# A change to a kernel

A Trainium2 kernel in Tile for eight cores. Each change is traced through the code before it is run; then its result is given, and at the end why.

## The kernel

This version passes the check below. Lines that stand in the diff are not repeated here, as marked.

~~~python
# ... lines 1 to 4 stand in the diff
BF = mybir.dt.bfloat16
F32 = mybir.dt.float32
U32 = mybir.dt.uint32
AF = mybir.ActivationFunctionType
OP = mybir.AluOpType
NC = 8
S = 64
HALF = 2.0 ** -0.5
EARLY = 16
# ... lines 14 to 28 stand in the diff
            ap = ins[key].rearrange(pat, **kw)
            t = pl.tile(list(ap.shape), BF, name=name)
            q.dma_start(out=t[:], in_=ap)
            setattr(self, name, t)
        self.rows = pl.tile([12, 128], BF, name="rows")
        self.crow = pl.tile([2, 256], BF, name="crow")
        self.brow = pl.tile([128, 1024], BF, name="brow")
# ... lines 36 to 61 stand in the diff
        w(nc.sync, "Wm", "L2_cond_weight_matrix", "(m p) n -> p m n", p=128)
        w(nc.sync, "Wx", "L3_cond_Wx", "(m p) n -> p m n", p=128)
        nc.sync.dma_start(out=Wh[:], in_=ins["L3_cond_Wh"].rearrange("(m p) n -> p m n", p=128))
    def load_x(self, xin, t0):
        for b in range(2):
            self.nc.sync.dma_start(out=xin[S * b:S * b + S, :], in_=self.ins["x"][b, bass.ds(t0, S), :])
    def consts(self):
        nc, pw = self.nc, self.pl
        self.ident = ident = pw.tile([128, 128], F32, name="ident")
        nc.gpsimd.memset(ident[:], 1.0)
        nc.gpsimd.affine_select(out=ident[:], in_=ident[:], pattern=[[-1, 128]], compare_op=OP.is_equal, fill=0.0, base=0, channel_multiplier=1)
        nc.vector.tensor_copy(self.ident_bf[:], ident[:])
        warm = pw.tile([1, 2], F32, name="warm")
        nc.vector.memset(warm[:], 0.0)
        nc.scalar.activation(warm[:], warm[:], AF.Sigmoid)
    def consts2(self):
        nc, pw, ident = self.nc, self.pl, self.ident
        self.mask = mask = pw.tile([128, 8], F32, name="mask")
        nc.gpsimd.memset(mask[:], 1.0)
        nc.gpsimd.affine_select(out=mask[:], in_=mask[:], pattern=[[-16, 8]], compare_op=OP.is_ge, fill=0.0, base=0, channel_multiplier=1)
        nc.gpsimd.affine_select(out=mask[:], in_=mask[:], pattern=[[16, 8]], compare_op=OP.is_ge, fill=0.0, base=15, channel_multiplier=-1)
        self.ones = pw.tile([128, 128], BF, name="ones")
        nc.vector.memset(self.ones[:], 1.0)
        self.bsel = bsel = pw.tile([2, 128], F32, name="bsel")
        nc.gpsimd.memset(bsel[:], 1.0)
        nc.gpsimd.affine_select(out=bsel[:], in_=bsel[:], pattern=[[1, 128]], compare_op=OP.is_ge, fill=0.0, base=0, channel_multiplier=-S)
        nc.gpsimd.affine_select(out=bsel[:], in_=bsel[:], pattern=[[-1, 128]], compare_op=OP.is_ge, fill=0.0, base=S - 1, channel_multiplier=S)
        self.iot = pw.tile([128, 2, 8], F32, name="iot")
        nc.gpsimd.iota(self.iot[:], pattern=[[0, 2], [1, 8]], base=0, channel_multiplier=0, allow_small_or_imprecise_dtypes=True)
        self.sel8 = pw.tile([8, 8, 128], BF, name="sel8")
        nc.vector.tensor_copy(self.sel8[:], ident[0:8, 0:8].unsqueeze(2).to_broadcast([8, 8, 128]))
    def columns(self):
        nc, pw, ib, condT = self.nc, self.pw, self.ident_bf, self.condT
        ct = self.ps([128, 64], BF)
        for m in range(2):
            nc.tensor.transpose(ct[:, 24 + 2 * m:26 + 2 * m], self.crow[:, 128 * m:128 * m + 128], ib[0:2, 0:2])
        nc.tensor.transpose(ct[:, 0:12], self.rows[:], ib[0:12, 0:12])
        nc.vector.tensor_copy(condT[:], ct[:, 24:28].rearrange("p (m b) -> p m b", m=2))
        self.cols = pw.tile([128, 12], F32, name="cols")
        nc.vector.tensor_copy(self.cols[:], ct[:, 0:12])
    def c(self, k, i, n=1):
        return self.cols[:, self.col[k] + i:self.col[k] + i + n]
    def keys(self):
        nc, pw, condT = self.nc, self.pw, self.condT
        self.Kd = pw.tile([128, 2, 2, 16], BF, name="Kd")
        self.Vd = pw.tile([128, 2, 2, 16], BF, name="Vd")
        nc.vector.memset(self.Kd[:], 0.0)
        nc.vector.memset(self.Vd[:], 0.0)
        kvp = self.ps([128, 4, 2])
        for j in range(4):
            for m in range(2):
                nc.tensor.matmul(kvp[:, j, :], lhsT=self.Wkv[:, m, 128 * j:128 * j + 128], rhs=condT[:, m, :], start=(m == 0), stop=(m == 1))
        kvd = pw.tile([128, 4, 2], F32, name="kvd")
        off = pw.tile([128, 4], F32, name="off")
        nc.vector.tensor_sub(off[:], self.c("L0_cond_b_kv", 0, 4), self.c("L0_cond_no_op_k", 0, 4))
        nc.vector.tensor_tensor(kvd[:], kvp[:], off[:].unsqueeze(2).to_broadcast([128, 4, 2]), OP.add)
        for m in range(2):
            nc.vector.tensor_tensor(self.Kd[:, :, m, 8 * m:8 * m + 8], self.mask[:].unsqueeze(1).to_broadcast([128, 2, 8]),
                                    kvd[:, m, :].unsqueeze(2).to_broadcast([128, 2, 8]), OP.mult)
        for m in range(2):
            nc.vector.tensor_tensor(self.Vd[:, :, m, 8 * m:8 * m + 8], self.mask[:].unsqueeze(1).to_broadcast([128, 2, 8]),
                                    kvd[:, 2 + m, :].unsqueeze(2).to_broadcast([128, 2, 8]), OP.mult)
        self.v0 = pw.tile([128, 2], BF, name="v0")
        nc.vector.tensor_copy(self.v0[:], self.c("L0_cond_no_op_v", 0, 2))
    def values(self):
        nc, pw = self.nc, self.pw
        Wpr = self.Wpr
        self.PV = pw.tile([16, 2, 256], BF, name="PV")
        pv = self.ps([16, 2, 256])
        for b in range(2):
            for m in range(2):
                nc.tensor.matmul(pv[:, b, :], lhsT=self.Vd[:, b, m, :], rhs=Wpr[:, m, :], start=(m == 0), stop=(m == 1))
        nc.vector.tensor_copy(self.PV[:], pv[:])
        oc = self.ps([128, 2])
        for j in range(2):
            for m in range(2):
                nc.tensor.matmul(oc[:, j:j + 1], lhsT=Wpr[:, m, 128 * j:128 * j + 128], rhs=self.v0[:, m:m + 1], start=(m == 0), stop=(m == 1))
        self.ocol = pw.tile([128, 2], F32, name="ocol")
        nc.vector.tensor_tensor(self.ocol[:], oc[:], self.c("L0_cond_b_proj", 0, 2), OP.add)
    def utter(self):
        nc, pw, pk, condT = self.nc, self.pw, self.pk, self.condT
        up = self.ps([128, 2, 2])
        for j in range(2):
            for m in range(2):
                nc.tensor.matmul(up[:, j, :], lhsT=self.Wp2[:, m, 128 * j:128 * j + 128], rhs=condT[:, m, :], start=(m == 0), stop=(m == 1))
        lt = self.ps([128, 2], BF)
        nc.tensor.transpose(lt[:], self.lrow[:], self.ident_bf[0:2, 0:2])
        lcol = pk.tile([128, 2], F32, name="lcol")
        nc.vector.tensor_copy(lcol[:], lt[:])
        u0 = pk.tile([128, 2, 2], F32, name="u0")
        nc.vector.tensor_tensor(u0[:], up[:], lcol[:].unsqueeze(2).to_broadcast([128, 2, 2]), OP.add)
        ue = pk.tile([128, 2, 2], F32, name="ue")
        nc.scalar.activation(ue[:], u0[:], AF.Erf, scale=HALF)
        self.uT = pw.tile([128, 2, 2], BF, name="uT")
        nc.vector.scalar_tensor_tensor(self.uT[:], ue[:], 1.0, u0[:], OP.add, OP.mult)
    def utter2(self):
        nc, pw = self.nc, self.pw
        cu = self.ps([2, 256])
        for m in range(2):
            nc.tensor.matmul(cu[:], lhsT=self.uT[:, m, :], rhs=self.Wm[:, m, :], start=(m == 0), stop=(m == 1))
        self.cu = pw.tile([2, 256], F32, name="cu")
        nc.vector.tensor_scalar(self.cu[:], cu[:], 0.5, None, OP.mult)
    def router_w(self):
        nc, pw = self.nc, self.pw
        rp = self.ps([128, 2, 16], BF)
        for m in range(2):
            nc.tensor.transpose(rp[:, m, 0:8], self.rtw[:, 128 * m:128 * m + 128], self.ident_bf[0:8, 0:8])
            nc.tensor.transpose(rp[:, m, 8:16], self.rttw[:, 128 * m:128 * m + 128], self.ident_bf[0:8, 0:8])
        self.rT = pw.tile([128, 2, 8], F32, name="rT")
        rtT = pw.tile([128, 2, 8], BF, name="rtT")
        nc.vector.tensor_copy(self.rT[:], rp[:, :, 0:8])
        nc.vector.tensor_copy(rtT[:], rp[:, :, 8:16])
        tp = self.ps([2, 8])
        for m in range(2):
            nc.tensor.matmul(tp[:], lhsT=self.condT[:, m, :], rhs=rtT[:, m, :], start=(m == 0), stop=(m == 1))
        self.tb = pw.tile([2, 8], F32, name="tb")
        nc.vector.tensor_copy(self.tb[:], tp[:])
    def transposed(self, dst, blocks, eng):
        nc = self.nc
        p = self.ps([128, len(blocks), 128], BF)
        for i, blk in enumerate(blocks):
            nc.tensor.transpose(p[:, i, :], blk, self.ident_bf[:])
        if eng is nc.scalar:
            nc.scalar.copy(dst, p[:])
        else:
            eng.tensor_copy(dst, p[:])
    def fill(self, n, rhs):
        w = rhs.shape[-1]
        for _ in range(n):
            self.nc.tensor.matmul(self.junk[:, 8:8 + w], lhsT=self.ident_bf[:], rhs=rhs, start=True, stop=True, skip_group_check=True)
    def up_w(self):
        nc, pw = self.nc, self.pw
        self.s1T = pw.tile([128, 8, 128], BF, name="s1T")
        self.s3T = pw.tile([128, 8, 128], BF, name="s3T")
        self.transposed(self.s1T[:], [self.sw1[:, a, 128 * m:128 * m + 128] for a in range(4) for m in range(2)], nc.scalar)
        self.transposed(self.s3T[:], [self.sw3[:, a, 128 * m:128 * m + 128] for a in range(4) for m in range(2)], nc.vector)
    def up_w2(self):
        nc, pw = self.nc, self.pw
        self.r1T = pw.tile([128, 16, 128], BF, name="r1T")
        for i in range(2):
            self.transposed(self.r1T[:, 8 * i:8 * i + 8], [self.rw1[:, e, 128 * m:128 * m + 128] for e in range(4 * i, 4 * i + 4) for m in range(2)],
                            nc.vector if i else nc.scalar)
    def down_s(self):
        nc, pw = self.nc, self.pw
        self.s2T = pw.tile([128, 4, 256], BF, name="s2T")
        self.transposed(self.s2T[:].rearrange("p a (m d) -> p (a m) d", m=2), [self.sw2[:, m, 128 * a:128 * a + 128] for a in range(4) for m in range(2)], nc.scalar)
        self.r2T = pw.tile([128, 8, 256], BF, name="r2T")
    def down_r(self, i):
        self.transposed(self.r2T[:, 4 * i:4 * i + 4, :].rearrange("h e (a d) -> h (e a) d", a=2),
                        [self.rw2[:, e, a, :] for e in range(4 * i, 4 * i + 4) for a in range(2)], self.nc.vector if i else self.nc.scalar)
    def run(self, xin, xz, x3t, first, xzs):
        nc, pk, ib = self.nc, self.pk, self.ident_bf
        def prep(f, *a):
            if first:
                f(*a)
        prep(self.columns)
        xp = self.ps([128, 2, 128], BF)
        for m in range(2):
            nc.tensor.transpose(xp[:, m, :], xin[:, 128 * m:128 * m + 128], ib[:])
        xTb = pk.tile([128, 2, 128], BF, name="xTb")
        nc.vector.tensor_copy(xTb[:], xp[:])
        prep(self.keys)
        q = self.ps([128, 2, 128])
        for j in range(2):
# ... lines 226 to 242 stand in the diff
                nc.tensor.matmul(a[:, j, S * b:S * b + S], lhsT=self.PV[:, b, 128 * j:128 * j + 128], rhs=w1[:, S * b:S * b + S], start=True, stop=True)
        x1 = pk.tile([128, 2, 128], F32, name="x1")
        x1b = pk.tile([128, 2, 128], BF, name="x1b")
        for j in range(2):
            nc.vector.scalar_tensor_tensor(x1[:, j, :], a[:, j, :], self.ocol[:, j:j + 1], xTb[:, j, :], OP.add, OP.add)
        nc.scalar.copy(x1b[:], x1[:])
        lg = self.ps([128, 8])
# ... lines 250 to 256 stand in the diff
        nc.vector.tensor_add(se[:], s[:], self.rb[:])
        mx = pk.tile([128, 8], F32, name="mx")
        ix = pk.tile([128, 8], U32, name="ix")
        nc.vector.max(mx[:], se[:])
        nc.vector.max_index(ix[:], mx[:], se[:])
        ixf = pk.tile([128, 2], F32, name="ixf")
        nc.vector.tensor_copy(ixf[:], ix[:, 0:2])
        oh = pk.tile([128, 2, 8], F32, name="oh")
        nc.vector.tensor_tensor(oh[:], self.iot[:], ixf[:].unsqueeze(2).to_broadcast([128, 2, 8]), OP.is_equal)
        tk = pk.tile([128, 8], F32, name="tk")
        nc.vector.tensor_add(tk[:], oh[:, 0, :], oh[:, 1, :])
        ssel = pk.tile([128, 8], F32, name="ssel")
        den = pk.tile([128, 4], F32, name="den")
        nc.vector.tensor_mul(ssel[:], s[:], tk[:])
        nc.vector.reduce_sum(den[:, 0:1], ssel[:], mybir.AxisListType.X)
        nc.vector.tensor_scalar(den[:, 1:2], den[:, 0:1], 1e-9, None, OP.add)
        nc.vector.tensor_scalar(den[:, 3:4], den[:, 0:1], 1e-9, None, OP.is_gt)
        nc.vector.reciprocal(den[:, 2:3], den[:, 1:2])
        g1 = pk.tile([128, 8], F32, name="g1")
        g0 = pk.tile([128, 8], F32, name="g0")
        nc.vector.tensor_scalar(g0[:], tk[:], 0.5, None, OP.mult)
# ... lines 278 to 283 stand in the diff
                for m in range(2):
                    nc.tensor.matmul(u[:, e, :], lhsT=getattr(self, w)[:, 2 * e + m, :], rhs=x1b[:, m, :], start=(m == 0), stop=(m == 1))
        sg = pk.tile([128, 4, 128], F32, name="sg")
        nc.scalar.activation(sg[:], u1[:], AF.Sigmoid)
        t1 = pk.tile([128, 4, 128], F32, name="t1")
# ... lines 289 to 295 stand in the diff
            for e in range(4):
                for m in range(2):
                    nc.tensor.matmul(r[:, e, :], lhsT=self.r1T[:, 8 * i + 2 * e + m, :], rhs=x1b[:, m, :], start=(m == 0), stop=(m == 1))
            er = pk.tile([128, 4, 128], F32, name=f"er{i}")
            nc.scalar.activation(er[:], r[:], AF.Erf, scale=HALF)
            g = pk.tile([128, 4, 128], F32, name=f"g{i}")
            nc.vector.scalar_tensor_tensor(g[:], er[:], 1.0, r[:], OP.add, OP.mult)
            gs.append(g)
        cp = self.ps([8, 128])
# ... lines 305 to 312 stand in the diff
            for e in range(4):
                nc.tensor.matmul(cb[:, e, :], lhsT=self.sel8[:, 4 * i + e, :], rhs=combT[:], start=True, stop=True)
            nc.vector.tensor_mul(hr[:, 4 * i:4 * i + 4, :], gs[i][:], cb[:])
        for i in range(2):
            prep(self.down_r, i)
        for j in range(2):
            for e in range(4):
# ... lines 320 to 335 stand in the diff
                j = 2 * gates[i // 2] + i % 2
                nc.tensor.matmul(z[:, i, :], lhsT=self.brow[:, 128 * j:128 * j + 128], rhs=self.ones[:], start=(i == 0), stop=False, skip_group_check=True)
        for m in range(2):
            for j in range(2):
                nc.tensor.matmul(y2[:, j, :], lhsT=self.Wm[:, 2 + m, 128 * j:128 * j + 128], rhs=x2b[:, m, :], start=False, stop=(m == 1), skip_group_check=True)
        prep(self.fill, 3, x2b[:].rearrange("p m n -> p (m n)"))
        x3 = pk.tile([128, 2, 128], F32, name="x3")
        x3b = pk.tile([128, 2, 128], BF, name="x3b")
        nc.vector.tensor_tensor(x3b[:], y2[:], x2[:], OP.add)
        nc.vector.tensor_tensor(x3[:], y2[:], x2[:], OP.add)
        for z, gates in zip(zs, halves):
            for i in range(4):
                j = 2 * gates[i // 2] + i % 2
                for m in range(2):
                    nc.tensor.matmul(z[:, i, :], lhsT=self.Wx[:, m, 128 * j:128 * j + 128], rhs=x3b[:, m, :], start=False, stop=(m == 1), skip_group_check=True)
        for n, d in [(EARLY, xzs), (S, xz)]:
            if d is None:
                continue
            dst = d.rearrange("p (t k b) -> p k b t", k=8, b=2)
# ... lines 355 to 370 stand in the diff
        condT = sb.tile([128, 2, 2], BF, name="condT")
        xza = sb.tile([128, S * 16], BF, name="xza")
        xzs = sb.tile([128, EARLY * 16], BF, name="xzs")
        Cs = sb.tile([128, 4], F32, name="Cs")
        x3a = sb.tile([128, 256], F32, name="x3a")
        xzb = sb.tile([128, 2 * S * 16], BF, name="xzb")
        x3b = sb.tile([128, 2 * 256], F32, name="x3b")
        exza = sb.tile([128, NC, S * 16], BF, name="exza")
        ex3a = sb.tile([128, NC, 256], F32, name="ex3a")
# ... lines 380 to 410 stand in the diff
        n = 0
        for d, m in pairs:
            n += cc.remote_dma_broadcast_einops(d[:], m[:], remote_sem=recv, repeat="R p f -> S p R f")
        cc.wait_inc(recv, n, acquire=[d[:] for d, _ in pairs])
def lstm_tiles(sb):
    G = 2 * NC
    hist = sb.tile([128, 2, G, 2, S], BF, name="hist")
# ... lines 418 to 424 stand in the diff
    FL = 480
    G = 2 * NC
    def gate_in(g):
        if g < NC:
            return xza[:] if g == 0 else exza[:, g, :]
        c, q = divmod(g - NC, 2)
        return exzb[:, NC // 2 + c, S * 16 * q:S * 16 * (q + 1)]
    def resid(g):
        if g < NC:
            return x3a[:] if g == 0 else ex3a[:, g, :]
# ... lines 435 to 524 stand in the diff
~~~

## The check

Each version is built for the chip and then run in the instruction-level simulator with its race detector on. The run must end, and the outputs must be finite and agree with the reference within bounds. A version can fail by a data race, a semaphore race, a deadlock, NaN or inf, wrong values, a read of memory that it has not written, or a refusal by the build. The simulator fills memory that was never written with NaN and refuses most reads of bytes that still belong to an earlier tile. Tile gives a tile its slot at its first write; tiles of one tag take their slots in the order in which the code first writes them, while other ready work may be reordered; a deadlock over slots is found when the kernel is built.

## Change 1, to the kernel above

~~~diff
--- before.py
+++ after.py
@@ -1,4 +1,3 @@
-import copy
 import concourse.bass as bass
 import concourse.tile as tile
 from concourse import mybir
@@ -14,15 +13,22 @@
 def input_shard_spec():
     return {}
 class Front:
-    def __init__(self, tc, ins, pl, condT, ident_bf):
-        self.tc, self.nc, self.ins, self.pl = tc, tc.nc, ins, pl
+    def __init__(self, tc, ins, pl, condT, ident_bf, banks):
+        self.tc, self.nc, self.ins, self.pl, self.pw, self.pk = tc, tc.nc, ins, pl, pl, pl
         self.condT, self.ident_bf = condT, ident_bf
-    def on(self, pw, pk, pp, py):
-        o = copy.copy(self)
-        o.pw, o.pk, o.pp, o.py = pw, pk, pp, py
-        return o
-    def ps(self, shape, dt=F32):
-        return self.pp.tile(shape, dt, name="ps")
+        self.banks, self.turn = banks, 0
+    def ps(self, shape, dt=F32, bank=None):
+        if bank is None:
+            bank = self.turn % 6
+            self.turn += 1
+        n = 1
+        for d in shape[1:]:
+            n *= d
+        t = self.banks[bank]
+        t = t[0:shape[0], 0:n] if dt == F32 else t[0:shape[0], 0:(n + 1) // 2].bitcast(dt)
+        if len(shape) == 2:
+            return t
+        return t.rearrange("p (a b) -> p a b", b=shape[2])
     def load(self, Wh, xin, t0):
         nc, ins, pl = self.nc, self.ins, self.pl
         def w(q, name, key, pat, **kw):
@@ -36,26 +42,27 @@
         self.rb = pl.tile([128, 8], BF, name="rb")
         nc.scalar.dma_start(out=self.crow[:], in_=ins["cond_1024"][:, :])
         self.load_x(xin, t0)
-        w(nc.scalar, "Wkv", "L0_cond_W_kv", "(m p) n -> p m n", p=128)
         r0 = 0
         self.col = {}
-        for k, n in [("L0_cond_b_kv", 4), ("L0_cond_no_op_k", 2), ("L0_cond_no_op_v", 2), ("L0_cond_b_q", 2), ("L0_cond_b_proj", 2)]:
+        for k, n, q in [("L0_cond_b_kv", 4, nc.scalar), ("L0_cond_no_op_k", 2, nc.scalar), ("L0_cond_no_op_v", 2, nc.gpsimd),
+                        ("L0_cond_b_q", 2, nc.gpsimd), ("L0_cond_b_proj", 2, nc.gpsimd)]:
             ap = ins[k].rearrange("(m p) -> m p", p=128) if "_b_" in k else ins[k].rearrange("a (m h) b d -> (a m b) (h d)", m=2)
-            nc.scalar.dma_start(out=self.rows[r0:r0 + n, :], in_=ap)
+            q.dma_start(out=self.rows[r0:r0 + n, :], in_=ap)
             self.col[k] = r0
             r0 += n
+        w(nc.scalar, "Wkv", "L0_cond_W_kv", "(m p) n -> p m n", p=128)
         w(nc.sync, "Wq", "L0_cond_W_q", "(m p) n -> p m n", p=128)
-        w(nc.sync, "sw1", "L1_cond_sw1", "(a p) d -> p a d", p=128)
         w(nc.sync, "Wpr", "L0_cond_W_proj", "(m p) n -> p m n", p=128)
         w(nc.gpsimd, "rtw", "L1_cond_router_w", "e d -> e d")
         w(nc.gpsimd, "rttw", "L1_cond_router_t_w", "e d -> e d")
-        w(nc.gpsimd, "lrow", "L2_cond_b_proj", "(m p) -> m p", p=128)
+        w(nc.sync, "sw1", "L1_cond_sw1", "(a p) d -> p a d", p=128)
         w(nc.sync, "sw3", "L1_cond_sw3", "(a p) d -> p a d", p=128)
         w(nc.sync, "rw1", "L1_cond_rw1", "e p d -> p e d")
-        w(nc.sync, "sw2", "L1_cond_sw2", "(a p) h -> p a h", p=128)
         nc.gpsimd.dma_start(out=self.rb[:], in_=ins["L1_cond_router_bias"].rearrange("(o e) -> o e", o=1).to_broadcast([128, 8]))
+        w(nc.gpsimd, "lrow", "L2_cond_b_proj", "(m p) -> m p", p=128)
         nc.vector.memset(self.brow[:], 0.0)
         nc.gpsimd.dma_start(out=self.brow[0:1, :], in_=ins["L3_cond_b"].rearrange("(o e) -> o e", o=1))
+        w(nc.sync, "sw2", "L1_cond_sw2", "(a p) h -> p a h", p=128)
         self.rw2 = pl.tile([128, 8, 2, 128], BF, name="rw2")
         nc.sync.dma_start(out=self.rw2[:], in_=ins["L1_cond_rw2"].rearrange("e (a p) h -> p e a h", p=128))
         w(nc.sync, "Wp2", "L2_cond_W_proj", "(m p) n -> p m n", p=128)
@@ -226,17 +233,17 @@
             for m in range(2):
                 nc.tensor.matmul(q[:, j, :], lhsT=self.Wq[:, m, 128 * j:128 * j + 128], rhs=xTb[:, m, :], start=(m == 0), stop=(m == 1))
         qT = pk.tile([128, 2, 128], BF, name="qT")
-        for j in range(2):
-            nc.scalar.activation(qT[:, j, :], q[:, j, :], AF.Identity, bias=self.c("L0_cond_b_q", j))
-        prep(self.values)
+        nc.scalar.activation(qT[:, 0, :], q[:, 0, :], AF.Identity, bias=self.c("L0_cond_b_q", 0))
+        nc.vector.tensor_scalar(qT[:, 1, :], q[:, 1, :], self.c("L0_cond_b_q", 1), None, OP.add)
         sc = self.ps([16, 128])
         for b in range(2):
             for m in range(2):
                 nc.tensor.matmul(sc[:, S * b:S * b + S], lhsT=self.Kd[:, b, m, :], rhs=qT[:, m, S * b:S * b + S], start=(m == 0), stop=(m == 1))
         w1 = pk.tile([16, 128], BF, name="w1")
         nc.scalar.activation(w1[:], sc[:], AF.Sigmoid)
+        prep(self.values)
         prep(self.router_w)
-        prep(self.utter)
+        prep(self.up_w)
         a = self.ps([128, 2, 128])
         for j in range(2):
             for b in range(2):
@@ -250,7 +257,6 @@
         nc.tensor.matmul(lg[:], lhsT=self.bsel[:], rhs=self.tb[:], start=True, stop=False)
         for m in range(2):
             nc.tensor.matmul(lg[:], lhsT=x1[:, m, :], rhs=self.rT[:, m, :], start=False, stop=(m == 1))
-        prep(self.up_w)
         s = pk.tile([128, 8], F32, name="s")
         nc.scalar.activation(s[:], lg[:], AF.Sigmoid)
         se = pk.tile([128, 8], F32, name="se")
@@ -278,6 +284,7 @@
         nc.vector.scalar_tensor_tensor(g1[:], ssel[:], den[:, 2:3], g0[:], OP.mult, OP.subtract)
         comb = pk.tile([128, 8], F32, name="comb")
         nc.vector.scalar_tensor_tensor(comb[:], g1[:], den[:, 3:4], g0[:], OP.mult, OP.add)
+        prep(self.up_w2)
         u1, u3 = self.ps([128, 4, 128]), self.ps([128, 4, 128])
         for u, w in ((u1, "s1T"), (u3, "s3T")):
             for e in range(4):
@@ -289,7 +296,7 @@
         nc.vector.tensor_mul(t1[:], sg[:], u1[:])
         hs = pk.tile([128, 4, 128], BF, name="hs")
         nc.vector.tensor_mul(hs[:], t1[:], u3[:])
-        prep(self.up_w2)
+        prep(self.down_s)
         gs = []
         for i in range(2):
             r = self.ps([128, 4, 128])
@@ -305,8 +312,7 @@
         nc.tensor.transpose(cp[:], comb[:], self.ident[:])
         combT = pk.tile([8, 128], BF, name="combT")
         nc.vector.tensor_scalar(combT[:], cp[:], 0.5, None, OP.mult)
-        prep(self.down_s)
-        y = self.py.tile([128, 2, 128], F32, name="y")
+        y = self.ps([128, 2, 128], bank=6)
         hr = pk.tile([128, 8, 128], BF, name="hr")
         for i in range(2):
             cb = self.ps([128, 4, 128])
@@ -320,16 +326,17 @@
                 nc.tensor.matmul(y[:, j, :], lhsT=self.s2T[:, e, 128 * j:128 * j + 128], rhs=hs[:, e, :], start=(e == 0), stop=False)
             for e in range(8):
                 nc.tensor.matmul(y[:, j, :], lhsT=self.r2T[:, e, 128 * j:128 * j + 128], rhs=hr[:, e, :], start=False, stop=(e == 7))
+        prep(self.utter)
         prep(self.utter2)
         prep(self.fill, 2, hr[:].rearrange("p m n -> p (m n)")[:, 0:480])
         x2 = pk.tile([128, 2, 128], F32, name="x2")
         x2b = pk.tile([128, 2, 128], BF, name="x2b")
         nc.vector.scalar_tensor_tensor(x2b[:], y[:], 1.0 / 3.0, x1[:], OP.mult, OP.add)
         nc.vector.scalar_tensor_tensor(x2[:], y[:], 1.0 / 3.0, x1[:], OP.mult, OP.add)
-        y2 = self.ps([128, 2, 128])
+        y2 = self.ps([128, 2, 128], bank=3)
         for j in range(2):
             nc.tensor.matmul(y2[:, j, :], lhsT=self.cu[:, 128 * j:128 * j + 128], rhs=self.bsel[:], start=(j == 0), stop=False, skip_group_check=True)
-        zs = [self.ps([128, 4, 128]) for _ in range(2)]
+        zs = [self.ps([128, 4, 128], bank=k) for k in (4, 6)]
         halves = [(1, 0), (3, 2)]
         for z, gates in zip(zs, halves):
             for i in range(8 // 2):
@@ -355,16 +362,16 @@
             src = [z[:].rearrange("p k (b t) -> p k b t", b=2)[:, :, :, 0:n] for z in zs]
             nc.scalar.copy(dst[:, 0:4], src[0])
             nc.vector.tensor_copy(dst[:, 4:8], src[1])
-        yt = self.ps([128, 256])
+        yt = self.ps([128, 256], bank=5)
         for j in range(2):
             nc.tensor.transpose(yt[:, 128 * j:128 * j + 128], x3[:, j, :], self.ident[:])
-        nc.vector.tensor_copy(x3t, yt[:])
+        nc.scalar.copy(x3t, yt[:])
         prep(self.fill, 3, x3b[:].rearrange("p m n -> p (m n)"))
 def kernel(tc: tile.TileContext, ins: dict, outs: list) -> None:
     nc = tc.nc
     out = outs[0]
     pid = nc.partition_id()
-    with tc.sbuf_pool(name="sb", bufs=1) as sb, tc.psum_pool(name="pz", bufs=1) as pz:
+    with tc.sbuf_pool(name="sb", bufs=1) as sb, tc.sbuf_pool(name="pl", bufs=1) as pl, tc.psum_pool(name="pz", bufs=1) as pz:
         zg = pz.tile([128, 512], F32, name="zg")
         Wh = sb.tile([128, 2, 1024], BF, name="Wh")
         ident_bf = sb.tile([128, 128], BF, name="ident_bf")
@@ -380,31 +387,31 @@
         exzb = sb.tile([128, NC, 2 * S * 16], BF, name="exzb")
         ex3b = sb.tile([128, NC, 512], F32, name="ex3b")
         lt = lstm_tiles(sb)
-        with tc.sbuf_pool(name="pl", bufs=1) as pl:
-            fr = Front(tc, ins, pl, condT, ident_bf)
-            fr.junk = zg
-            nc.vector.memset(zg[:, 0:8], 0.0)
-            nc.vector.memset(Cs[:], 0.0)
-            xin = pl.tile([128, 256], BF, name="xin")
-            fr.consts()
-            fr.load(Wh, xin, pid * S)
-            fr.consts2()
-            nc.gpsimd.memset(xzb[:], 0.0)
-            nc.gpsimd.memset(x3b[:], 0.0)
-            with tc.If(pid > 3):
-                with tc.sbuf_pool(name="pv", bufs=1) as pw, tc.sbuf_pool(name="pj", bufs=1) as pk, \
-                        tc.psum_pool(name="pq", bufs=6) as pp, tc.psum_pool(name="pr", bufs=1) as py:
-                    fb = fr.on(pw, pk, pp, py)
-                    for q in range(2):
-                        xi = pk.tile([128, 256], BF, name="xi")
-                        fb.load_x(xi, pid * (2 * S) + q * S)
-                        fb.run(xi, xzb[:, S * 16 * q:S * 16 * (q + 1)], x3b[:, 256 * q:256 * q + 256], q == 0, None)
-            with tc.sbuf_pool(name="pw", bufs=1) as pw, tc.sbuf_pool(name="pk", bufs=1) as pk, \
-                    tc.psum_pool(name="pp", bufs=6) as pp, tc.psum_pool(name="py", bufs=1) as py:
-                fr.on(pw, pk, pp, py).run(xin, xza[:], x3a[:], True, xzs[:])
+        banks = [pz.tile([128, 512], F32, name=f"bank{i}") for i in range(7)]
+        fr = Front(tc, ins, pl, condT, ident_bf, banks)
+        fr.junk = zg
+        nc.vector.memset(zg[:, 0:8], 0.0)
+        nc.vector.memset(Cs[:], 0.0)
+        xin = sb.tile([128, 256], BF, name="xin")
+        fr.consts()
+        fr.load(Wh, xin, pid * S)
+        fr.consts2()
+        nc.gpsimd.memset(xzb[:], 0.0)
+        nc.gpsimd.memset(x3b[:], 0.0)
+        fr.run(xin, xza[:], x3a[:], True, xzs[:])
+        with tc.If(pid > 3):
+            with tc.sbuf_pool(name="pk", bufs=1) as pk:
+                fr.pk = pk
+                for q in range(2):
+                    xi = pk.tile([128, 256], BF, name="xi")
+                    fr.load_x(xi, pid * (2 * S) + q * S)
+                    fr.run(xi, xzb[:, S * 16 * q:S * 16 * (q + 1)], x3b[:, 256 * q:256 * q + 256], False, None)
+        idle = sb.tile([128, 8, 256], F32, name="idle")
+        for _ in range(5):
+            nc.gpsimd.tensor_copy(idle[:], x3a[:].unsqueeze(1).to_broadcast([128, 8, 256]))
         gather(tc, [(exza, xza), (ex3a, x3a), (exzb, xzb), (ex3b, x3b)])
         with tc.If(pid == 0, preferred_fallthrough_block=True):
-            lstm(tc, out, lt, Wh, ident_bf, condT, zg, Cs, xzs, xza, x3a, exza, ex3a, exzb, ex3b)
+            lstm(tc, out, lt, banks, Wh, ident_bf, condT, zg, Cs, xzs, xza, x3a, exza, ex3a, exzb, ex3b)
 def gather(tc, pairs):
     with tc.collective(replica_groups=[list(range(NC))], shared_outs=[d[:] for d, _ in pairs], sems=1) as cc:
         (recv,) = cc.sems
@@ -418,7 +425,7 @@
     Is = [sb.tile([128, 8], F32, name=f"ia{i}") for i in range(2)]
     Os = [sb.tile([128, 4], F32, name=f"os{i}") for i in range(2)]
     return hist, Is, Os, [sb.tile([128, 256], BF, name=f"ot{g}") for g in range(G)]
-def lstm(tc, out, lt, Wh, ident_bf, condT, zg, Cs, xzs, xza, x3a, exza, ex3a, exzb, ex3b):
+def lstm(tc, out, lt, banks, Wh, ident_bf, condT, zg, Cs, xzs, xza, x3a, exza, ex3a, exzb, ex3b):
     nc = tc.nc
     gate_cols = [256, 0, 768, 512]
     GE = "sem-ge"
@@ -435,90 +442,83 @@
         c, q = divmod(g - NC, 2)
         return ex3b[:, NC // 2 + c, 256 * q:256 * q + 256]
     hist, Is, Os, ots = lt
-    with tc.psum_pool(name="lp", bufs=1) as lp:
-        P = [lp.tile([128, 512], F32, name=f"p{g}") for g in range(4)]
-        Cp = lp.tile([128, 8], F32, name="Cp")
-        FT = lp.tile([128, 8], F32, name="FT")
-        op = lp.tile([128, 512], F32, name="op")
-        for si, (T0, T1) in enumerate([(0, (G - 1) * S), ((G - 1) * S, G * S)]):
-            sP, sA, sD, sX, sY, sO, sQ = [tc.alloc_semaphore(f"{n}{si}") for n in "PADXYOQ"]
-            dn = {}
-            n = T1 - T0
-            nq = 0
-            with tc.tile_critical(done=dn):
-                def xz_mm(t):
-                    r, tt = divmod(T0 + t, S)
-                    zsrc = xzs[:] if T0 + t < EARLY else gate_in(r)
-                    for g in range(4):
-                        o = 16 * tt + 4 * g
-                        mm = nc.tensor.matmul(P[g][:, 0:4], lhsT=ident_bf[:], rhs=zsrc[:, o:o + 4], start=True, stop=False, skip_group_check=True)
-                        if t:
-                            mm.wait_op(sA, 3 * (t - 1) + 2, GE)
-                def fill(w, wait=None):
-                    mm = nc.tensor.matmul(op[:, 0:w], lhsT=ident_bf[:], rhs=Wh[:, 0, 0:w], start=True, stop=True, skip_group_check=True)
-                    if wait:
-                        mm.wait_op(sQ, wait, GE)
-                xz_mm(0)
+    P, (Cp, FT, op) = banks[0:4], banks[4:7]
+    for si, (T0, T1) in enumerate([(0, (G - 1) * S), ((G - 1) * S, G * S)]):
+        sP, sA, sD, sX, sY, sO, sQ = [tc.alloc_semaphore(f"{n}{si}") for n in "PADXYOQ"]
+        dn = {}
+        n = T1 - T0
+        nq = 0
+        with tc.tile_critical(done=dn):
+            def xz_mm(t):
+                r, tt = divmod(T0 + t, S)
+                zsrc = xzs[:] if T0 + t < EARLY else gate_in(r)
+                for g in range(4):
+                    o = 16 * tt + 4 * g
+                    mm = nc.tensor.matmul(P[g][:, 0:4], lhsT=ident_bf[:], rhs=zsrc[:, o:o + 4], start=True, stop=False, skip_group_check=True)
+                    if t:
+                        mm.wait_op(sA, 3 * (t - 1) + 2, GE)
+            def fill(w, wait=None):
+                mm = nc.tensor.matmul(op[:, 0:w], lhsT=ident_bf[:], rhs=Wh[:, 0, 0:w], start=True, stop=True, skip_group_check=True)
+                if wait:
+                    mm.wait_op(sQ, wait, GE)
+            xz_mm(0)
+            fresh = False
+            for t in range(n):
+                T = T0 + t
+                r, tt = divmod(T, S)
+                h = condT if T == 0 else hist[:, :, (T - 1) // S, :, (T - 1) % S]
+                for g in range(4):
+                    for m in range(2):
+                        for k in range(2):
+                            c0 = gate_cols[g] + 128 * k
+                            mm = nc.tensor.matmul(P[g][:, 2 * k:2 * k + 2], lhsT=Wh[:, m, c0:c0 + 128], rhs=h[:, m, :], start=False, stop=(m == 1), skip_group_check=True)
+                            if t and g == 0 and m == 0 and k == 0:
+                                mm.wait_op(sD, 2 * t, GE)
+                    mm.then_inc(sP, 1)
+                ob = r and tt == S // 2
+                fill(FL, nq if fresh else None)
                 fresh = False
-                for t in range(n):
-                    T = T0 + t
-                    r, tt = divmod(T, S)
-                    h = condT if T == 0 else hist[:, :, (T - 1) // S, :, (T - 1) % S]
-                    for g in range(4):
-                        for m in range(2):
-                            for k in range(2):
-                                c0 = gate_cols[g] + 128 * k
-                                mm = nc.tensor.matmul(P[g][:, 2 * k:2 * k + 2], lhsT=Wh[:, m, c0:c0 + 128], rhs=h[:, m, :], start=False, stop=(m == 1), skip_group_check=True)
-                                if t and g == 0 and m == 0 and k == 0:
-                                    mm.wait_op(sD, 2 * t, GE)
-                        mm.then_inc(sP, 1)
-                    ob = r and tt == S // 2
-                    fill(FL, nq if fresh else None)
-                    fresh = False
+                fill(FL)
+                if not ob:
                     fill(FL)
-                    if not ob:
-                        fill(FL)
-                        if T < 3:
-                            fill(512)
-                            fill(512)
-                    else:
-                        opb = op[:, 0:128].bitcast(BF)
-                        for m in range(2):
-                            tr = nc.tensor.transpose(opb[:, 128 * m:128 * m + 128], hist[:, m, r - 1].rearrange("p b t -> p (b t)"), ident_bf[:])
-                        tr.then_inc(sO, 1)
-                    if t + 1 < n:
-                        xz_mm(t + 1)
-                    ia, os = Is[t % 2], Os[t % 2]
-                    nc.scalar.activation(FT[:, 0:4], P[0][:, 0:4], AF.Sigmoid).wait_op(sP, 4 * t + 1, GE).then_inc(sY, 1)
-                    nc.scalar.activation(ia[:, 0:8:2], P[1][:, 0:4], AF.Sigmoid).wait_op(sP, 4 * t + 2, GE).then_inc(sA, 1)
-                    nc.scalar.activation(zg[:, 1:8:2], P[2][:, 0:4], AF.Tanh).wait_op(sP, 4 * t + 3, GE).then_inc(sX, 1)
-                    nc.scalar.activation(os[:], P[3][:, 0:4], AF.Sigmoid).wait_op(sP, 4 * t + 4, GE).then_inc(sA, 1)
-                    nc.scalar.activation(FT[:, 4:8], Cp[:, 1:8:2], AF.Tanh).wait_op(sD, 2 * t + 1, GE).then_inc(sA, 1)
-                    nc.vector.tensor_mul(ia[:, 1:8:2], FT[:, 0:4], Cs[:]).wait_op(sY, 2 * t + 1, GE).then_inc(sX, 1)
-                    nc.vector.tensor_tensor_scan(Cp[:], zg[:, 0:8], ia[:], 0.0, OP.mult, OP.add).wait_op(sX, 2 * t + 2, GE).then_inc(sD, 1)
-                    nc.vector.tensor_mul(hist[:, :, r, :, tt], os[:].rearrange("p (m b) -> p m b", m=2), FT[:, 4:8].rearrange("p (m b) -> p m b", m=2)).wait_op(sA, 3 * t + 3, GE).then_inc(sD, 1)
-                    nc.vector.tensor_copy(Cs[:], Cp[:, 1:8:2]).wait_op(sD, 2 * t + 1, GE).then_inc(sY, 1)
-                    if ob:
-                        nq += 1
-                        fresh = True
-                        nc.vector.tensor_tensor(ots[r - 1][:], resid(r - 1), opb, OP.add).wait_op(sO, nq, GE).then_inc(sQ, 1)
-                early = T0 == 0
-                rr = range(0, G - 2) if early else [G - 2]
-                dn[(sP, 4 * n)] = [ident_bf[:], Wh[:], exzb[:]] + ([condT[:], xzs[:], xza[:], exza[:]] if early else [])
-                dn[(sA, 3 * n)] = [p[:] for p in P]
-                dn[(sD, 2 * n)] = [hist[:], FT[:], zg[:], Is[0][:], Is[1][:], Os[0][:], Os[1][:]]
-                dn[(sY, 2 * n)] = [Cs[:], Cp[:]]
-                dn[(sX, 2 * n)] = []
-                dn[(sO, nq)] = []
-                dn[(sQ, nq)] = [op[:], ex3b[:]] + ([x3a[:], ex3a[:]] if early else []) + [ots[g][:] for g in rr]
-            for g in rr:
-                store(nc, out, ots[g], g)
-        g = G - 1
-        pt = P[0][:, 0:128].bitcast(BF)
-        for m in range(2):
-            nc.tensor.transpose(pt[:, 128 * m:128 * m + 128], hist[:, m, g].rearrange("p b t -> p (b t)"), ident_bf[:])
-        nc.vector.tensor_tensor(ots[g][:], resid(g), pt, OP.add)
-        store(nc, out, ots[g], g)
+                else:
+                    opb = op[:, 0:128].bitcast(BF)
+                    for m in range(2):
+                        tr = nc.tensor.transpose(opb[:, 128 * m:128 * m + 128], hist[:, m, r - 1].rearrange("p b t -> p (b t)"), ident_bf[:])
+                    tr.then_inc(sO, 1)
+                if t + 1 < n:
+                    xz_mm(t + 1)
+                ia, os = Is[t % 2], Os[t % 2]
+                nc.scalar.activation(FT[:, 0:4], P[0][:, 0:4], AF.Sigmoid).wait_op(sP, 4 * t + 1, GE).then_inc(sY, 1)
+                nc.scalar.activation(ia[:, 0:8:2], P[1][:, 0:4], AF.Sigmoid).wait_op(sP, 4 * t + 2, GE).then_inc(sA, 1)
+                nc.scalar.activation(zg[:, 1:8:2], P[2][:, 0:4], AF.Tanh).wait_op(sP, 4 * t + 3, GE).then_inc(sX, 1)
+                nc.scalar.activation(os[:], P[3][:, 0:4], AF.Sigmoid).wait_op(sP, 4 * t + 4, GE).then_inc(sA, 1)
+                nc.scalar.activation(FT[:, 4:8], Cp[:, 1:8:2], AF.Tanh).wait_op(sD, 2 * t + 1, GE).then_inc(sA, 1)
+                nc.vector.tensor_mul(ia[:, 1:8:2], FT[:, 0:4], Cs[:]).wait_op(sY, 2 * t + 1, GE).then_inc(sX, 1)
+                nc.vector.tensor_tensor_scan(Cp[:, 0:8], zg[:, 0:8], ia[:], 0.0, OP.mult, OP.add).wait_op(sX, 2 * t + 2, GE).then_inc(sD, 1)
+                nc.vector.tensor_mul(hist[:, :, r, :, tt], os[:].rearrange("p (m b) -> p m b", m=2), FT[:, 4:8].rearrange("p (m b) -> p m b", m=2)).wait_op(sA, 3 * t + 3, GE).then_inc(sD, 1)
+                nc.vector.tensor_copy(Cs[:], Cp[:, 1:8:2]).wait_op(sD, 2 * t + 1, GE).then_inc(sY, 1)
+                if ob:
+                    nq += 1
+                    fresh = True
+                    nc.vector.tensor_tensor(ots[r - 1][:], resid(r - 1), opb, OP.add).wait_op(sO, nq, GE).then_inc(sQ, 1)
+            early = T0 == 0
+            rr = range(0, G - 2) if early else [G - 2]
+            dn[(sP, 4 * n)] = [ident_bf[:], Wh[:], exzb[:]] + ([condT[:], xzs[:], xza[:], exza[:]] if early else [])
+            dn[(sA, 3 * n)] = [p[:] for p in P]
+            dn[(sD, 2 * n)] = [hist[:], FT[:], zg[:], Is[0][:], Is[1][:], Os[0][:], Os[1][:]]
+            dn[(sY, 2 * n)] = [Cs[:], Cp[:]]
+            dn[(sX, 2 * n)] = []
+            dn[(sO, nq)] = []
+            dn[(sQ, nq)] = [op[:], ex3b[:]] + ([x3a[:], ex3a[:]] if early else []) + [ots[g][:] for g in rr]
+        for g in rr:
+            store(nc, out, ots[g], g)
+    g = G - 1
+    pt = P[0][:, 0:128].bitcast(BF)
+    for m in range(2):
+        nc.tensor.transpose(pt[:, 128 * m:128 * m + 128], hist[:, m, g].rearrange("p b t -> p (b t)"), ident_bf[:])
+    nc.vector.tensor_tensor(ots[g][:], resid(g), pt, OP.add)
+    store(nc, out, ots[g], g)
 def store(nc, out, ot, g):
     for b in range(2):
         nc.sync.dma_start(out=out[b, S * g:S * g + S, :], in_=ot[S * b:S * b + S, :])
~~~

### Trace

1. Hunks in order.
- `copy` and `on` go. `ps` hands out views of seven fixed `[128, 512]` F32 tiles: `turn % 6`, or a named `bank`.
- `load`: DMAs reordered; the rows for `no_op_v`, `b_q`, `b_proj` move to `nc.gpsimd`.
- `run`: `qT[:, 1, :]` is written on VectorE; `values`, `up_w`, `up_w2`, `down_s`, `utter` move; `y` takes bank 6, `y2` bank 3, `zs` banks 4 and 6, `yt` bank 5; the `x3t` copy moves to ScalarE.
- `kernel`: `pl` lives throughout; the main `run` comes first, and the `pid > 3` runs follow with `first` False; `idle` with five GpSimd copies is new.
- `lstm`: `P`, `Cp`, `FT`, `op` become banks 0-3, 4, 5, 6; the scan writes `Cp[:, 0:8]`; the `T < 3` fills go.

2. PSUM space. `zg` plus seven tiles of 2 KiB per partition make 8 banks, the whole of PSUM. The largest views, `[128, 4, 128]` F32 (512 words), `[16, 2, 256]` (512) and `[128, 8, 128]` BF (1024/2 = 512), each fill one bank exactly. `lt` `[128, 2]` BF is one word bitcast to two elements.

3. Rotation in the first run. Does a view get overwritten before its last reader in code order? Tile orders accesses to one tile by its access history, so only code order matters.
- Turns 0-5, banks 0-5: `ct`, `xp`, `kvp`, `q`, `sc`, `pv`.
- Turns 6-11: `oc` 0, `rp` 1, `tp` 2, `s1T` 3, `s3T` 4, `a` 5.
- Turns 12-17: `lg` 0, `r1T` 1 and 2, `u1` 3, `u3` 4, `s2T` 5.
- Turns 18-23: `r` 0 and 1, `cp` 2, `cb` 3 and 4, `down_r(0)` 5.
- Turns 24-27: `down_r(1)` 0, `up` 1, `lt` 2, `cu` 3.

Each view is read before the next allocation six turns later. The pairs alive together differ: `u1`/`u3` in 3/4, `up`/`lt` in 1/2. `y` sits in bank 6, which `% 6` never yields.

4. Named banks at the tail of `run`. `cu` in bank 3 is drained by `tensor_scalar(self.cu[:], cu[:], 0.5, ...)` into SBUF before `y2` starts there, and `y2` reads the SBUF `self.cu`. `y` in bank 6 is last read by the two `scalar_tensor_tensor` into `x2b` and `x2`; the `brow` matmuls into `zs[1]` come after them in the code. `y2` (3), `zs` (4, 6) and `yt` (5) are pairwise distinct.

5. Written-bits. The Trainium skill, PSUM — Partial Sum Buffer, states that a first matmul clears the bits of the whole bank on the quadrants written, and later matmuls overwrite where the bit is clear. `y2` uses `start=(j == 0)` on 128 partitions: bank 3 is cleared, j = 1 overwrites columns 128-255, and the `Wm` matmuls add. `z` uses `start=(i == 0)` likewise. No other group starts in banks 3, 4 or 6 between those matmuls; the `fill` calls go to `zg[:, 8:...]`. Stale bits from earlier users of a bank are wiped by each group's own start.

6. Rotation in the `If` runs. Nine rotating calls per run. For q = 0, turns 28-36: `xp` 4, `q` 5, `sc` 0, `a` 1, `lg` 2, `u1` 3, `u3` 4, `r` 5 and 0, which is nine before `cp`; the count is therefore twelve, with `cp` 1, `cb` 2 and 3 (turns 37-39). For q = 1, turn 40 gives 40 % 6 = 4, the same banks again. `xp` in bank 4 follows the copies out of `zs[0]`; `q` in bank 5 follows the copy out of `yt`. The last `cb` in bank 3 is read into `hr` before `y2`.

7. Moved preparations: is each product written before its first read? `PV` and `ocol` (`values`) precede `a` and `x1`. `tb`, `rT` precede `lg`. `s1T`, `s3T` precede `u1`; `r1T` precedes `r`; `down_s` creates `r2T` before `down_r`; `utter` writes `uT` one line before `utter2`. All are allocated from `pw`, which is `pl`, so the `If` runs with `first` False read tiles that are still live. `fr.pk = pk` is set after the first run, and `utter`'s `pk` tiles belong to that run only.

8. Tags in `pl`, now shared at `bufs=1`. The work names (`xTb`, `qT`, `w1`, `s`, `g1`, `g0`, `x3`, `x3b`, ...) against the weight and constant names: the loop tiles are `g0`/`g1` from `f"g{i}"`, the same tags as the router's `g1` and `g0`. The router pair is last read by the instruction that writes `comb`, which depends on `s` only and precedes the loop's writes; the slot is released without waiting on `g`. `pk`'s `x3b` lies in another pool than the kernel's `x3b` in `sb`.

9. New operands. `tensor_scalar(qT[:, 1, :], q[:, 1, :], ...)` has one PSUM input, an F32 pointer scalar from `cols` and a BF output in SBUF. ScalarE reads the other half of bank 3; Tile serialises two engines on one bank within a tile. `nc.scalar.copy(x3t, yt[:])` is F32 to F32. The GpSimd row DMAs write `rows[6:12]` without cast; `columns` reads all 12 rows afterwards. The `idle` copies read SBUF `x3a`, written by the `x3t` copy, and touch no PSUM. The five writes to `idle` are outside any critical section and tracked by Tile; nothing reads `idle`.

10. SBUF, per partition. `sb`: `exza` 16, `ex3a` 8, `exzb` 32, `ex3b` 16, `hist` 8, `ots` 8, `Wh` 4, `idle` 8, the rest about 11: 111 KiB. `pl`: weights about 25, transposed weights about 16, work tiles about 25. The `If` pool adds about 25. The total is near 202 KiB at the most generous and nearer 192 when work is summed (`sg`, `t1`, `er0/1`, `g0/1` 12, `hr` 2, `hs` 1, `x1`-`x3` 4.5, rest 2: 21.5), against about 208 usable. Only `idle` and one work set are growth.

11. `lstm`. The waits are carried over line for line. `Cp[:, 0:8]` matches `zg[:, 0:8]` and `ia[:]`; `Cp[:, 1:8:2]` and `FT[:, 0:4]`, `FT[:, 4:8]` keep their columns and are written before being read at t = 0 (`sD` 1, `sY` 1, `sA` 3). The removed `fill(512)` calls carry no wait and no increment; the first waited fill has `nq` ≥ 1 at T = 97. The `dn` entries name `P`, `Cp`, `FT`, `op` whole. The earlier users of these banks are ordinary instructions on the same tiles, ordered by Tile ahead of the section; how it enters the section is in the builder and is not printed. The final `pt` in bank 0 follows `dn[(sA, 3 * n)]`.

12. Weighing. No printed line shows an overwrite, an unwritten read or a lost wait. The riskiest new access is `zs[1]` reusing `y`'s bank 6, closed by the `x2b`/`x2` reads standing before the `start=(i == 0)` matmul. Residual risks are SBUF space and bank tiles tracked across `If` blocks. The version should pass.

Verdict before the run: it passes the check (chance of passing: 77 in 100).

### Result

The version passed the check.

## Why change 1 passed

A near version deadlocked:

~~~text
concourse.bass_interp.DeadlockException: Deadlock detected!
Tile x3b_520 (needed by I-521, InstTensorTensor from kernel.py::351) is waiting for a slot of tag 'x3b' (without tag= or offset=, a tile's tag is its name) of pool 'sb' (bufs=1); all of that tag's slots are held by x3b_116.
If the tiles on a line above must be live at the same time, raise bufs= for their tag or give some of them another tag.
Core 0, ins I-522, InstTensorTensor from kernel.py::352 deadlocked waiting for instruction I-521, InstTensorTensor from kernel.py::351 to start in instruction I-522
[cut]
~~~

From that version to this one:

~~~diff
--- before.py
+++ after.py
@@ -372,5 +372,5 @@
     out = outs[0]
     pid = nc.partition_id()
-    with tc.sbuf_pool(name="sb", bufs=1) as sb, tc.psum_pool(name="pz", bufs=1) as pz:
+    with tc.sbuf_pool(name="sb", bufs=1) as sb, tc.sbuf_pool(name="pl", bufs=1) as pl, tc.psum_pool(name="pz", bufs=1) as pz:
         zg = pz.tile([128, 512], F32, name="zg")
         Wh = sb.tile([128, 2, 1024], BF, name="Wh")
@@ -389,5 +389,5 @@
         lt = lstm_tiles(sb)
         banks = [pz.tile([128, 512], F32, name=f"bank{i}") for i in range(7)]
-        fr = Front(tc, ins, sb, condT, ident_bf, banks)
+        fr = Front(tc, ins, pl, condT, ident_bf, banks)
         fr.junk = zg
         nc.vector.memset(zg[:, 0:8], 0.0)
~~~

`ps` now returns views of seven long-lived PSUM tiles, so code order alone decides whether a value survives its bank's reuse. In the first run the rotation gives turns 0 to 27, each view read before its bank returns six turns later; `y` in bank 6 is read into `x2b` and `x2` before `start=(i == 0)` restarts that bank for `zs[1]`.

The closest break was in SBUF. `Front.__init__` sets `pw` and `pk` to the pool it receives, and `run` allocates `pk.tile([128, 2, 128], BF, name="x3b")`. The kernel holds `sb.tile([128, 2 * 256], F32, name="x3b")`, first written by `nc.gpsimd.memset(x3b[:], 0.0)` before `fr.run` and still used by the `pid > 3` runs and `gather`. The message states the rule: without `tag=` or `offset=` a tile's tag is its name, and a tag has `bufs` slots in its pool.

The near version passed `sb` to `Front`, so both tiles shared tag 'x3b' at `bufs=1`. `x3b_520`, needed by I-521, waited for the slot held by `x3b_116`, the kernel's tile (the only other tile of that name in `sb`, since the `pid > 3` runs allocate from `pk`), whose release needs `gather`, which needs `xza` computed from `run`'s `x3b`; I-522 stood behind I-521. `Front(tc, ins, pl, condT, ident_bf, banks)` keeps the names in different pools. A slot deadlock found at build gives no program.

The trace in hindsight. The forecast was right. Step 8 decided it: `run`'s `x3b` lies in another pool than the `x3b` of `sb`.

Step 6: "Nine rotating calls per run" is false; there are twelve, as that step then corrects. Step 10: "the rest about 11: 111 KiB" is slightly high; `xza` 2, `xzb` 4, `x3a` 1, `x3b` 2, `xzs` 0.5, `xin` 0.5, `ident_bf` 0.25 and small tiles make about 10.4, so about 110. Its "work tiles about 25" is about 21.5; the sum of the loaded weights rested on shapes not printed. Its "transposed weights about 16" is 14 (`s1T` 2, `s3T` 2, `r1T` 4, `s2T` 2, `r2T` 4). Its "nearer 192" does not follow from its own terms, which give 111 + 25 + 16 + 2 × 21.5 = 195, and it lists no term for the constants in `pl` such as `brow` and `sel8`, 2 KiB each. In step 8, `comb` does not depend on `s` only: it also needs `rb` and `iot`, though none of the loop's `g` tiles.

Step 11 rested on unprinted builder behaviour at the critical section's entry. The pass settles SBUF space and bank tracking across `If` blocks for build and simulator; the chip was not run.

To carry over. When a change merges Tile pools or hands a helper a different pool, list the tile names on both sides: two tiles of one name, without `tag=` or `offset=`, in one pool share a slot if their tag has `bufs=1`, and deadlock if the first's release needs work that depends on the second.
